# A change to a kernel

A Trainium2 kernel in raw Bass. Each change is traced through the code before it is run; then its result is given, and at the end why.

## The inputs

The reference program's inputs, by name, type and shape:

~~~text
r_numerical_input: float32 [1024, 13]
r_categorical_inputs: int32 [1024, 26]
L0_rec_emb_tables: float32 [26, 12500, 128]
L0_rec_bw0: float32 [512, 13]
L0_rec_bb0: float32 [512]
L0_rec_bw1: float32 [256, 512]
L0_rec_bb1: float32 [256]
L0_rec_bw2: float32 [128, 256]
L0_rec_bb2: float32 [128]
L0_rec_tw0: float32 [1024, 480]
L0_rec_tb0: float32 [1024]
L0_rec_tw1: float32 [1024, 1024]
L0_rec_tb1: float32 [1024]
L0_rec_tw2: float32 [512, 1024]
L0_rec_tb2: float32 [512]
L0_rec_tw3: float32 [256, 512]
L0_rec_tb3: float32 [256]
L0_rec_tw4: float32 [1, 256]
L0_rec_tb4: float32 [1]
~~~

## The kernel

This version passes the check below.

~~~python
from contextlib import ExitStack
import concourse.bass as bass
import concourse.mybir as mybir
F32 = mybir.dt.float32
F32R = mybir.dt.float32r
I32 = mybir.dt.int32
ALU = mybir.AluOpType
ACT = mybir.ActivationFunctionType
P = 128
B = 1024
TILES = B // P
GROUPS = TILES // 2
N = 2 * P
DENSE = 13
TABLES = 26
D = 128
BOT = (512, 256, 128)
TOP = (1024, 1024, 512, 256)
PAIRS = TABLES * (TABLES + 1) // 2
TOP_IN = D + PAIRS + 1
HALF = TABLES // 2
TURNS = (4, 3, 3, 3)
TURN0 = tuple(sum(TURNS[:q]) for q in range(4))
NT = 2 * len(TURNS)
SLOT = 32
QUAD = 4
QROWS = P // QUAD
SPANS = 4
SPAN = QROWS // SPANS
PER_BANK = 4
SMALL = 14
SMALL_HALF = SMALL // 2
def big_column(c, r):
    return 18 - r + 4 * c
def small_place():
    place = []
    for c in range(3):
        for r in range(4):
            j, at = 11 + r - 4 * c, 32 * r + big_column(c, r)
            place.append((j, c, at))
            if c == 2 and r < 2:
                place.append((2 - r, c, at + j))
    return place
SMALL_PLACE = small_place()
KCH = (4, 8, 8, 4)
STAGE = 1024
STAGES = 3
W_OFF = [sum(KCH[m] * TOP[m] for m in range(n)) for n in range(4)]
W_COLS = W_OFF[3] + KCH[3] * TOP[3]
LOADS = W_COLS // STAGE
BOT_BLOCKS = [(n, m) for n in range(3) for m in range(BOT[n] // P)]
TOP_BLOCKS = [(n, m) for n in range(4) for m in range(TOP[n] // P)]
HID = len(TOP_BLOCKS) - TOP[3] // P
NB = len(TOP_BLOCKS) + 1
BOT_PARTS = GROUPS
BOT_N = B // BOT_PARTS
BOT_NB = len(BOT_BLOCKS) * BOT_PARTS
PART0 = [0, 8, 16]
VECS = (4, 2, 1, 8, 8, 4, 2, 2)
V_BOT = (0, 4, 6)
V_TOP = (7, 15, 23, 27)
V_LAST = 29
def tile_units(d):
    return [("turn", d, c) for c in range(NT)] + [("dots", d, s) for s in range(SPANS)]
LEAD = 4
UNTIL = 0.65
def group_order(next_units, lead_units):
    cost = [KCH[n] for n, _ in TOP_BLOCKS]
    order = []
    done = 0
    placed = [0, 0]
    for i, c in enumerate(cost):
        order.append(("block", i))
        done += c / sum(cost)
        for n, (units, share) in enumerate(((next_units, done / UNTIL),
                                            (lead_units, (done - UNTIL) / (1 - UNTIL)))):
            due = max(0, min(len(units), int(len(units) * share + 1e-6)))
            order += units[placed[n]:due]
            placed[n] = max(due, placed[n])
        if i == HID - 1:
            order.append(("split",))
    return order + [("last",)]
PAIR_UNITS = tile_units(0) + tile_units(1)
ORDER = group_order(PAIR_UNITS[LEAD:], [("turn", 2, c) for c in range(LEAD)])
NEXT_LAST_ORDER = group_order(PAIR_UNITS[LEAD:], [])
LAST_ORDER = [("block", i) for i in range(len(TOP_BLOCKS))] + [("last",)]
def start_order():
    units = tile_units(0) + tile_units(1) + [("turn", 2, c) for c in range(LEAD)]
    blocks = [4, 2, 5, 1, 1, 5, 1, 2] + [0] * 8 + [4, 1, 2]
    order, w, b = [], 0, 0
    while units or w < LOADS:
        for _ in range(blocks.pop(0) if blocks else 0):
            order.append(("bottom", *divmod(b, len(BOT_BLOCKS))))
            b += 1
            if b > 3 and w < LOADS:
                order.append(("weights", w))
                w += 1
        if units:
            order.append(units.pop(0))
        if w < LOADS and b > 7:
            order.append(("weights", w))
            w += 1
    assert b == BOT_PARTS * len(BOT_BLOCKS)
    return order + [("split",)]
START_ORDER = start_order()
def build(nc, xT, idx, tables, bw0, bw1, bw2, w0, w1, w2, w3, vecs, last_bias, out):
    with ExitStack() as ctx:
        def sb(name, shape, dt, stack=ctx):
            return stack.enter_context(nc.sbuf_tensor(name, shape, dt))
        def sem(name):
            return ctx.enter_context(nc.semaphore(name))
        w_hi = sb("w_hi", [P, W_COLS], F32R)
        w_lo = sb("w_lo", [P, W_COLS], F32R)
        bottom = sb("bottom", [P, B], F32)
        ident = sb("ident", [P, P], F32)
        vec = sb("vec", [P, sum(VECS)], F32)
        bias4 = sb("bias4", [P, 1], F32)
        rows_of = sb("rows_of", [P, TILES * TABLES], I32)
        rows_now = sb("rows_now", [P, 2, TABLES], I32)
        gathered = sb("gathered", [P, HALF, D], F32)
        vT = sb("vT", [P, QROWS, QUAD, SLOT], F32)
        pairs = sb("pairs", [P, 3, 2, P], F32)
        relu = sb("relu", [P, 2, N], F32)
        y = sb("y", [P, TILES], F32)
        dots_j = sb("dots_j", [32 + SMALL_HALF, SMALL_HALF, P], F32)
        with ExitStack() as first:
            idx_raw = sb("idx_raw", [P, TILES * TABLES], I32, first)
            idx_wrap = sb("idx_wrap", [P, TILES * TABLES], I32, first)
            x_in = sb("x_in", [DENSE, B], F32, first)
            bw0_sb = sb("bw0_sb", [DENSE, BOT[0]], F32, first)
            bw1_sb = sb("bw1_sb", [P, BOT[0] // P, BOT[1]], F32, first)
            bw2_sb = sb("bw2_sb", [P, BOT[1] // P, BOT[2]], F32, first)
            hb0 = sb("hb0", [P, BOT[0] // P, BOT_N], F32, first)
            hb1 = sb("hb1", [P, BOT[1] // P, BOT_N], F32, first)
            stage = sb("stage", [P, STAGES, STAGE], F32, first)
        h_a = sb("h_a", [P, 8, 2, N], F32R)
        h_b = sb("h_b", [P, 8, 2, N], F32R)
        acc = ctx.enter_context(nc.psum_tensor("acc", [P, 2, 512], F32))
        turned = ctx.enter_context(nc.psum_tensor("turned", [P, 2, 512], F32))
        dots = ctx.enter_context(nc.psum_tensor("dots", [P, 2, 2, 512], F32))
        small_in = sem("small_in")
        idx_in = sem("idx_in")
        stage_in = [sem(f"stage_in{s}") for s in range(STAGES)]
        w_hi_done = sem("w_hi_done")
        w_lo_done = sem("w_lo_done")
        ident_zero = sem("ident_zero")
        ident_done = sem("ident_done")
        base_done = sem("base_done")
        idx_steps = sem("idx_steps")
        rows_copied = sem("rows_copied")
        rows_in = [sem(f"rows_in{q}") for q in range(len(TURNS))]
        part_free = sem("part_free")
        turn_done = sem("turn_done")
        vT_act = sem("vT_act")
        vT_dve = sem("vT_dve")
        vT_pads = sem("vT_pads")
        vT_bottom = sem("vT_bottom")
        span_done = sem("span_done")
        span_act = sem("span_act")
        span_dve = sem("span_dve")
        pairs_zero = sem("pairs_zero")
        pairs_in = sem("pairs_in")
        x_hi_done = sem("x_hi_done")
        x_lo_done = sem("x_lo_done")
        block_done = sem("block_done")
        block_read = sem("block_read")
        part_done = sem("part_done")
        y_out = sem("y_out")
        def w_part(w, n, k, m):
            at = W_OFF[n] + k * TOP[n] + m * P
            return w[:, at:at + P]
        def rows_of_group(g):
            return bass.ds(g * N, N)
        def layer_in(n):
            return (h_b, h_a, h_b, h_a)[n]
        def out_of(n):
            return (h_a, h_b, h_a)[n]
        block = ctx.enter_context(nc.Block())
        @block.sync
        def _(sp):
            sp.dma_start(idx_raw[:], idx).then_inc(idx_in, 16)
            sp.dma_start(x_in[:], xT).then_inc(small_in, 16)
            sp.dma_start(bw0_sb[:], bw0).then_inc(small_in, 16)
            sp.dma_start(vec[:], vecs).then_inc(small_in, 16)
            sp.dma_start(bw1_sb[:], bw1.rearrange("(k p) o -> p k o", p=P)).then_inc(small_in, 16)
            sp.dma_start(bw2_sb[:], bw2.rearrange("(k p) o -> p k o", p=P)).then_inc(small_in, 16)
            sp.dma_start(bias4[:], last_bias.to_broadcast([P, 1])).then_inc(small_in, 16)
            def load_weights(n):
                s = n % STAGES
                if n >= STAGES:
                    sp.wait_ge(w_lo_done, n - STAGES + 1)
                layer = max(m for m in range(4) if W_OFF[m] <= n * STAGE)
                src = (w0, w1, w2, w3)[layer]
                chunks = STAGE // TOP[layer]
                k = (n * STAGE - W_OFF[layer]) // TOP[layer]
                sp.dma_start(stage[:, s, :].rearrange("p (k o) -> p k o", k=chunks),
                             src[k * P:(k + chunks) * P, :].rearrange("(k p) o -> p k o", p=P)
                             ).then_inc(stage_in[s], 16)
            def move_pairs(t, d):
                sp.wait_ge(span_act, SPANS * (t + 1))
                sp.wait_ge(span_dve, SPANS * (t + 1))
                for j, c, at in SMALL_PLACE:
                    lower = j <= SMALL_HALF
                    sp.dma_start(pairs[at:at + j, c, d, :],
                                 dots_j[32 * lower:32 * lower + j, (j - 1) % SMALL_HALF, :]
                                 ).then_inc(pairs_in, 16)
            for n in range(LOADS):
                load_weights(n)
            with sp.Fori(0, GROUPS) as g:
                for d in range(2):
                    move_pairs(2 * g + d, d)
            sp.wait_ge(block_read, BOT_NB + NB * GROUPS)
            sp.dma_start(out.rearrange("(p t) o -> p (t o)", p=P), y[:]).then_inc(y_out, 16)
            sp.wait_ge(y_out, 16)
        @block.gpsimd
        def _(pool):
            nc.gpsimd.iota(rows_of[:], [[0, TILES], [tables.shape[0] // TABLES, TABLES]],
                           base=0, channel_multiplier=0).then_inc(base_done, 1)
            nc.gpsimd.memset(ident[:], 0.0).then_inc(ident_zero, 1)
            pool.wait_ge(ident_zero, 1)
            nc.gpsimd.affine_select(out=ident[:], in_=ident[:], compare_op=ALU.not_equal, fill=1.0, base=0,
                                    pattern=[[-1, P]], channel_multiplier=1).then_inc(ident_done, 1)
            def take_rows(t, d):
                nc.gpsimd.tensor_copy(rows_now[:, d, :], rows_of[:, bass.ds(t * TABLES, TABLES)]
                                      ).then_inc(rows_copied, 1)
            def gather(t, d, half, first_use=False):
                for q, n in enumerate(TURNS):
                    if not first_use:
                        pool.wait_ge(turn_done, NT * t + 4 * half + q - 3)
                        pool.sem_inc(part_free, 1)
                    for e in range(TURN0[q], TURN0[q] + n):
                        c = HALF * half + e
                        nc.gpsimd.indirect_dma_start(
                            gathered[:, e, :], None, tables,
                            bass.IndirectOffsetOnAxis(ap=rows_now[:, d, c:c + 1], axis=0)
                        ).then_inc(rows_in[q], 16)
            pool.wait_ge(idx_steps, 4)
            take_rows(0, 0)
            take_rows(1, 1)
            pool.wait_ge(rows_copied, 2)
            gather(0, 0, 0, first_use=True)
            gather(0, 0, 1)
            for half in range(2):
                gather(1, 1, half)
            with pool.Fori(1, TILES // 2) as k:
                for q, n in enumerate(TURNS):
                    pool.wait_ge(rows_in[q], 16 * n * 2 * 2 * k)
                for d in range(2):
                    take_rows(2 * k + d, d)
                pool.wait_ge(rows_copied, 2 * (k + 1))
                for d in range(2):
                    for half in range(2):
                        gather(2 * k + d, d, half)
        @block.tensor
        def _(pe):
            def products(out_ap, terms, done):
                for n, (lhsT, rhs) in enumerate(terms):
                    last = nc.tensor.matmul(out_ap, lhsT, rhs, start=(n == 0), stop=(n == len(terms) - 1))
                last.then_inc(done, 1)
            def bottom_block(h, i):
                n, m = BOT_BLOCKS[i]
                b = len(BOT_BLOCKS) * h + i
                if b >= 2:
                    pe.wait_ge(block_read, b - 1)
                if m == 0 and b > 0:
                    pe.wait_ge(block_read, b)
                o = slice(m * P, (m + 1) * P)
                if n == 0:
                    terms = [(bw0_sb[:, o], x_in[:, h * BOT_N:(h + 1) * BOT_N])]
                elif n == 1:
                    terms = [(bw1_sb[:, k, o], hb0[:, k, :]) for k in range(BOT[0] // P)]
                else:
                    terms = [(bw2_sb[:, k, o], hb1[:, k, :]) for k in range(BOT[1] // P)]
                products(acc[:, b % 2, 0:BOT_N], terms, block_done)
            def turn(t, c, first_use=False):
                q, half = c % 4, c // 4
                pe.wait_ge(rows_in[q], 16 * TURNS[q] * (2 * t + half + 1))
                if not first_use:
                    pe.wait_ge(vT_act if c % 2 else vT_dve, 4 * t + c // 2)
                for e in range(TURNS[q]):
                    last = nc.tensor.transpose(turned[:, c % 2, e * P:(e + 1) * P],
                                               gathered[:, TURN0[q] + e, :], ident[:])
                last.then_inc(turn_done, 1)
            def span(t, s, first_use=False):
                if s == 0:
                    pe.wait_ge(vT_act, 4 * (t + 1))
                    pe.wait_ge(vT_dve, 4 * (t + 1))
                    pe.wait_ge(vT_bottom, t + 1)
                if not first_use:
                    pe.wait_ge(span_act, SPANS * t + s - 1)
                    pe.wait_ge(span_dve, SPANS * t + s - 1)
                for e in range(SPAN):
                    a = SPAN * s + e
                    at = (e % PER_BANK) * QUAD * TABLES
                    last = nc.tensor.matmul(dots[:, s % 2, e // PER_BANK, at:at + QUAD * TABLES],
                                            vT[:, a].rearrange("p q n -> p (q n)"), vT[:, a, :, 1:TABLES + 1],
                                            start=True, stop=True)
                last.then_inc(span_done, 1)
            def top_block(g, i):
                n, m = TOP_BLOCKS[i]
                pe.wait_ge(block_read, BOT_NB + NB * g + i - 1)
                h = layer_in(n)
                for k in range(KCH[n]):
                    if m == 0 and n == 0 and k < 2:
                        pe.wait_ge(x_lo_done, 2 * g + k + 1)
                    if m == 0 and n > 0:
                        pe.wait_ge(part_done, HID * g + PART0[n - 1] + k + 1)
                    for f, (w, part) in enumerate(((w_hi, 0), (w_hi, 1), (w_lo, 0))):
                        last = nc.tensor.matmul(acc[:, i % 2, 0:N], w_part(w, n, k, m), h[:, k, part, 0:N],
                                                start=(k == 0 and f == 0), stop=(k == KCH[n] - 1 and f == 2))
                last.then_inc(block_done, 1)
            def last_layer(g):
                pe.wait_ge(block_read, BOT_NB + NB * g + NB - 1)
                for d in range(2):
                    for k in range(TOP[3] // P):
                        last = nc.tensor.matmul(acc[:, 1, d:d + 1], relu[:, k, d * P:(d + 1) * P],
                                                vec[:, V_LAST + k:V_LAST + k + 1],
                                                start=(k == 0), stop=(k == TOP[3] // P - 1))
                last.then_inc(block_done, 1)
            pe.wait_ge(small_in, 16 * 6)
            pe.wait_ge(ident_done, 1)
            pe.wait_ge(vT_pads, 1)
            for step in START_ORDER:
                if step[0] == "bottom":
                    bottom_block(*step[1:])
                if step[0] == "turn":
                    turn(step[1], step[2], first_use=(step[1] == 0 and step[2] < 2))
                if step[0] == "dots":
                    span(step[1], step[2], first_use=(step[1] == 0 and step[2] < 2))
            pe.wait_ge(w_lo_done, LOADS)
            def run_group(order, g, t):
                for step in order:
                    if step[0] == "turn":
                        turn(t + step[1], step[2])
                    if step[0] == "dots":
                        span(t + step[1], step[2])
                    if step[0] == "block":
                        top_block(g, step[1])
                    if step[0] == "last":
                        last_layer(g)
            with pe.Fori(0, GROUPS - 2) as g:
                run_group(ORDER, g, 2 * g + 2)
            run_group(NEXT_LAST_ORDER, GROUPS - 2, TILES - 2)
            run_group(LAST_ORDER, GROUPS - 1, TILES)
        def copy_turn(engine_copy, t, c):
            q, half = c % 4, c // 4
            first_slot = 1 + HALF * half + TURN0[q]
            return engine_copy(vT[:, :, :, first_slot:first_slot + TURNS[q]].rearrange("p a q n -> p n q a"),
                               turned[:, c % 2, 0:TURNS[q] * P].rearrange("p (n q a) -> p n q a", q=QUAD, a=QROWS))
        def dots_of(g, rows, s, columns):
            return dots[32 * g:32 * g + rows, s % 2, :, 0:PER_BANK * QUAD * TABLES].rearrange(
                "p b (a q j) -> p b a q j", a=PER_BANK, q=QUAD)[:, :, :, g, columns]
        def copy_big(engine_copy, s, g, r, d):
            rows = big_column(2, r)
            b0 = g * QROWS + s * SPAN
            dst = pairs[32 * r:32 * r + rows, :, d, b0:b0 + SPAN].rearrange("p c (b a) -> p b a c", a=PER_BANK)
            return engine_copy(dst, dots_of(g, rows, s, slice(big_column(0, r) - 1, rows, 4)))
        def copy_small(engine_copy, s, g, lower):
            rows = SMALL_HALF if lower else SMALL
            b0 = g * QROWS + s * SPAN
            first = 0 if lower else SMALL_HALF
            dst = dots_j[32 * lower:32 * lower + rows, :, b0:b0 + SPAN].rearrange("p j (b a) -> p b a j", a=PER_BANK)
            return engine_copy(dst, dots_of(g, rows, s, slice(first, first + SMALL_HALF)))
        SPAN_ACT = (0,)
        SPAN_DVE = (1, 2, 3)
        def copy_span(engine_copy, s, quadrants, d):
            for g in quadrants:
                for lower in (True, False):
                    copy_small(engine_copy, s, g, lower)
                for r in range(4):
                    last = copy_big(engine_copy, s, g, r, d)
            return last
        @block.scalar
        def _(act):
            def bottom_block(h, i):
                n, m = BOT_BLOCKS[i]
                b = len(BOT_BLOCKS) * h + i
                act.wait_ge(block_done, b + 1)
                dst = bottom[:, h * BOT_N:(h + 1) * BOT_N] if n == 2 else (hb0, hb1)[n][:, m, :]
                nc.scalar.activation(dst, acc[:, b % 2, 0:BOT_N], ACT.Relu,
                                     bias=vec[:, V_BOT[n] + m:V_BOT[n] + m + 1]).then_inc(block_read, 1)
            def weights_high(n):
                act.wait_ge(stage_in[n % STAGES], 16 * (n // STAGES + 1))
                nc.scalar.copy(w_hi[:, n * STAGE:(n + 1) * STAGE], stage[:, n % STAGES, :]
                               ).then_inc(w_hi_done, 1)
            def turn(t, c):
                if c == NT - 1:
                    act.wait_ge(turn_done, NT * t + c + 1)
                    nc.scalar.copy(vT[:, :, :, 0].rearrange("p a q -> p q a"),
                                   bottom[:, bass.ds(t * P, P)].rearrange("p (q a) -> p q a", q=QUAD)
                                   ).then_inc(vT_bottom, 1)
                if c % 2:
                    act.wait_ge(turn_done, NT * t + c + 1)
                    copy_turn(nc.scalar.copy, t, c).then_inc(vT_act, 1)
            def span(t, s, d, first_use=False):
                if s == 0 and not first_use:
                    act.wait_ge(pairs_in, 16 * SMALL * t)
                    if not isinstance(t, int):
                        act.wait_ge(x_lo_done, t - d)
                act.wait_ge(span_done, SPANS * t + s + 1)
                copy_span(nc.scalar.copy, s, SPAN_ACT, d).then_inc(span_act, 1)
            def split_input(g):
                nc.scalar.copy(h_b[:, 0, 0, 0:N], bottom[:, rows_of_group(g)]).then_inc(x_hi_done, 1)
                act.wait_ge(pairs_in, 16 * SMALL * 2 * (g + 1))
                act.wait_ge(span_dve, SPANS * 2 * (g + 1))
                nc.scalar.copy(h_b[:, 1:4, 0, 0:N], pairs[:].rearrange("p c d b -> p c (d b)")).then_inc(x_hi_done, 1)
            def top_block(g, i):
                n, m = TOP_BLOCKS[i]
                bias = vec[:, V_TOP[n] + m:V_TOP[n] + m + 1]
                act.wait_ge(block_done, BOT_NB + NB * g + i + 1)
                if i < HID:
                    if i >= 2:
                        act.wait_ge(part_done, HID * g + i - 1)
                    nc.scalar.activation(relu[:, i % 2, 0:N], acc[:, i % 2, 0:N], ACT.Relu, bias=bias)
                    nc.scalar.activation(out_of(n)[:, m, 0, 0:N], acc[:, i % 2, 0:N], ACT.Relu, bias=bias
                                         ).then_inc(block_read, 1)
                else:
                    act.wait_ge(part_done, HID * g + min(i - 1, HID))
                    nc.scalar.activation(relu[:, i % 2, 0:N], acc[:, i % 2, 0:N], ACT.Relu, bias=bias
                                         ).then_inc(block_read, 1)
            def last_layer(g):
                act.wait_ge(block_done, BOT_NB + NB * (g + 1))
                nc.scalar.activation(y[:, bass.ds(2 * g, 2)], acc[:, 1, 0:2], ACT.Identity,
                                     bias=bias4[:, 0:1]).then_inc(block_read, 1)
            act.wait_ge(small_in, 16 * 6)
            for step in START_ORDER:
                if step[0] == "bottom":
                    bottom_block(*step[1:])
                if step[0] == "weights":
                    weights_high(step[1])
                if step[0] == "turn":
                    if step[1:] == (0, NT - 1):
                        act.wait_ge(block_read, len(BOT_BLOCKS))
                    turn(*step[1:])
                if step[0] == "dots":
                    if step[1:] == (0, 0):
                        act.wait_ge(pairs_zero, 1)
                    span(step[1], step[2], step[1], first_use=(step[1] == 0))
                if step[0] == "split":
                    act.wait_ge(block_read, BOT_NB)
                    act.wait_ge(w_lo_done, LOADS)
                    split_input(0)
            def run_group(order, g, t):
                for step in order:
                    if step[0] == "turn":
                        turn(t + step[1], step[2])
                    if step[0] == "dots":
                        span(t + step[1], step[2], step[1])
                    if step[0] == "split":
                        split_input(g + 1)
                    if step[0] == "block":
                        top_block(g, step[1])
                    if step[0] == "last":
                        last_layer(g)
            with act.Fori(0, GROUPS - 2) as g:
                run_group(ORDER, g, 2 * g + 2)
            run_group(NEXT_LAST_ORDER, GROUPS - 2, TILES - 2)
            run_group(LAST_ORDER, GROUPS - 1, TILES)
        @block.vector
        def _(dve):
            def low_part(out_ap, whole, high, done):
                nc.vector.tensor_tensor(out_ap, whole, high.bitcast(F32), ALU.subtract).then_inc(done, 1)
            def weights_low(n):
                cols = slice(n * STAGE, (n + 1) * STAGE)
                dve.wait_ge(w_hi_done, n + 1)
                low_part(w_lo[:, cols], stage[:, n % STAGES, :], w_hi[:, cols], w_lo_done)
            def turn(t, c):
                if c % 2 == 0:
                    dve.wait_ge(turn_done, NT * t + c + 1)
                    copy_turn(nc.vector.tensor_copy, t, c).then_inc(vT_dve, 1)
            def span(t, s, d, first_use=False):
                if s == 0 and not first_use:
                    dve.wait_ge(pairs_in, 16 * SMALL * t)
                    if not isinstance(t, int):
                        dve.wait_ge(x_lo_done, t - d)
                dve.wait_ge(span_done, SPANS * t + s + 1)
                copy_span(nc.vector.tensor_copy, s, SPAN_DVE, d).then_inc(span_dve, 1)
            def split_input(g):
                dve.wait_ge(x_hi_done, 2 * g + 1)
                low_part(h_b[:, 0, 1, 0:N], bottom[:, rows_of_group(g)], h_b[:, 0, 0, 0:N], x_lo_done)
                dve.wait_ge(x_hi_done, 2 * g + 2)
                low_part(h_b[:, 1:4, 1, 0:N], pairs[:].rearrange("p c d b -> p c (d b)"), h_b[:, 1:4, 0, 0:N], x_lo_done)
            def top_block(g, i):
                if i < HID:
                    n, m = TOP_BLOCKS[i]
                    h = out_of(n)
                    dve.wait_ge(block_read, BOT_NB + NB * g + i + 1)
                    low_part(h[:, m, 1, 0:N], relu[:, i % 2, 0:N], h[:, m, 0, 0:N], part_done)
            vocab = tables.shape[0] // TABLES
            dve.wait_ge(idx_in, 16)
            nc.vector.tensor_scalar(idx_wrap[:], idx_raw[:], 0, vocab, ALU.is_lt, ALU.mult).then_inc(idx_steps, 1)
            dve.wait_ge(idx_steps, 1)
            nc.vector.tensor_tensor(idx_wrap[:], idx_raw[:], idx_wrap[:], ALU.add).then_inc(idx_steps, 1)
            dve.wait_ge(idx_steps, 2)
            nc.vector.tensor_scalar(idx_raw[:], idx_wrap[:], 0, vocab - 1, ALU.max, ALU.min).then_inc(idx_steps, 1)
            dve.wait_ge(idx_steps, 3)
            dve.wait_ge(base_done, 1)
            nc.vector.tensor_tensor(rows_of[:], rows_of[:], idx_raw[:], ALU.add).then_inc(idx_steps, 1)
            nc.vector.memset(vT[:, :, :, TABLES + 1:SLOT], 0.0).then_inc(vT_pads, 1)
            nc.vector.memset(pairs[:], 0.0).then_inc(pairs_zero, 1)
            for step in START_ORDER:
                if step[0] == "weights":
                    weights_low(step[1])
                if step[0] == "turn":
                    turn(*step[1:])
                if step[0] == "dots":
                    if step[1:] == (0, 0):
                        dve.wait_ge(pairs_zero, 1)
                    span(step[1], step[2], step[1], first_use=(step[1] == 0))
                if step[0] == "split":
                    split_input(0)
            def run_group(order, g, t):
                for step in order:
                    if step[0] == "turn":
                        turn(t + step[1], step[2])
                    if step[0] == "dots":
                        span(t + step[1], step[2], step[1])
                    if step[0] == "split":
                        split_input(g + 1)
                    if step[0] == "block":
                        top_block(g, step[1])
            with dve.Fori(0, GROUPS - 2) as g:
                run_group(ORDER, g, 2 * g + 2)
            run_group(NEXT_LAST_ORDER, GROUPS - 2, TILES - 2)
            run_group(LAST_ORDER, GROUPS - 1, TILES)
def kernel(**inputs):
    import numpy as np
    import concourse.bacc as bacc
    from concourse.bass_utils import run_bass_kernel_spmd as run
    a = {k.removeprefix("L0_rec_"): np.asarray(v) for k, v in inputs.items()}
    def by_block(v):
        return v.reshape(-1, P).T
    xT = a["r_numerical_input"].reshape(P, TILES, DENSE).transpose(2, 1, 0).reshape(DENSE, B)
    idx = a["r_categorical_inputs"].reshape(P, TILES * TABLES)
    vecs = np.concatenate([by_block(a[k]) for k in ("bb0", "bb1", "bb2", "tb0", "tb1", "tb2", "tb3")]
                          + [by_block(a["tw4"].reshape(-1))], axis=1)
    pair = np.full((3, P), -1)
    for c in range(3):
        for r in range(4):
            j = big_column(c, r)
            pair[c, 32 * r:32 * r + j] = D + j * (j - 1) // 2 + np.arange(j)
    for j, c, at in SMALL_PLACE:
        pair[c, at:at + j] = D + j * (j - 1) // 2 + np.arange(j)
    pair[np.unravel_index(np.argmin(pair), pair.shape)] = TOP_IN - 1
    feature = np.concatenate([np.arange(D), pair.reshape(-1)])
    w0 = np.zeros((feature.size, TOP[0]), a["tw0"].dtype)
    w0[feature >= 0] = a["tw0"].T[feature[feature >= 0]]
    arrays = {
        "xT": xT, "idx": idx, "tables": a["emb_tables"].reshape(-1, D),
        "bw0": a["bw0"].T, "bw1": a["bw1"].T, "bw2": a["bw2"].T,
        "w0": w0, "w1": a["tw1"].T, "w2": a["tw2"].T, "w3": a["tw3"].T,
        "vecs": vecs, "last_bias": a["tb4"].reshape(1, 1),
    }
    arrays = {k: np.ascontiguousarray(v) for k, v in arrays.items()}
    nc = bacc.Bacc("TRN2", target_bir_lowering=False, num_devices=1)
    args = [nc.dram_tensor(k, v.shape, mybir.dt.from_np(v.dtype), kind="ExternalInput").ap()
            for k, v in arrays.items()]
    out = nc.dram_tensor("out", (B, 1), F32, kind="ExternalOutput").ap()
    build(nc, *args, out)
    return run(nc, [arrays], core_ids=[0]).results[0]["out"]
~~~

## The check

Each version is built for the chip and then run in the instruction-level simulator with its race detector on. The run must end, and the outputs must be finite and agree with the reference within bounds. A version can fail by a data race, a semaphore race, a deadlock, NaN or inf, wrong values, a read of memory that it has not written, or a refusal by the build. The simulator fills memory that was never written with NaN and refuses most reads of bytes that still belong to an earlier tile. The race detector takes semaphore waits and drains, with what follows from them, as order. Queue order serves between TensorE's matmuls and transposes, except in the row-tile case below; on another engine it does not order a compute instruction's write after an earlier compute instruction's read, whatever the distance. It also counts as data races, when nothing orders them, two engines on one PSUM bank and 32-partition quadrant, reads included; two matmuls from different row tiles of one tiling mode into one bank and quadrant; and two Pool instructions in which different Q7 cores both read or both write the same 16 partitions, the cores being counted from each operand's start partition. A wait on an engine's compute instruction covers its earlier compute instructions. Most reads of SBUF or PSUM bytes last written under another tensor's name are refused, padding included.

## Change 1, to the kernel above

~~~diff
--- before.py
+++ after.py
@@ -85,22 +85,20 @@
 NEXT_LAST_ORDER = group_order(PAIR_UNITS[LEAD:], [])
 LAST_ORDER = [("block", i) for i in range(len(TOP_BLOCKS))] + [("last",)]
 def start_order():
-    units = tile_units(0) + tile_units(1) + [("turn", 2, c) for c in range(LEAD)]
-    blocks = [4, 2, 5, 1, 1, 5, 1, 2] + [0] * 8 + [4, 1, 2]
-    order, w, b = [], 0, 0
-    while units or w < LOADS:
-        for _ in range(blocks.pop(0) if blocks else 0):
+    first, second = tile_units(0), tile_units(1)
+    units = first[:NT]
+    for s in range(SPANS):
+        units += [first[NT + s], second[s]]
+    units += second[SPANS:] + [("turn", 2, c) for c in range(LEAD)]
+    blocks = [4, 2, 5, 1, 2, 4, 1, 2] + [0] * 8 + [4, 1, 1, 1] + [0] * (SPANS + LEAD)
+    order, b = [], 0
+    for n, unit in enumerate(units):
+        for _ in range(blocks[n]):
             order.append(("bottom", *divmod(b, len(BOT_BLOCKS))))
             b += 1
-            if b > 3 and w < LOADS:
-                order.append(("weights", w))
-                w += 1
-        if units:
-            order.append(units.pop(0))
-        if w < LOADS and b > 7:
-            order.append(("weights", w))
-            w += 1
-    assert b == BOT_PARTS * len(BOT_BLOCKS)
+        order.append(unit)
+        if n < LOADS:
+            order.append(("weights", n))
     return order + [("split",)]
 START_ORDER = start_order()
 def build(nc, xT, idx, tables, bw0, bw1, bw2, w0, w1, w2, w3, vecs, last_bias, out):
@@ -204,9 +202,12 @@
                     sp.dma_start(pairs[at:at + j, c, d, :],
                                  dots_j[32 * lower:32 * lower + j, (j - 1) % SMALL_HALF, :]
                                  ).then_inc(pairs_in, 16)
-            for n in range(LOADS):
+            for n in range(LOADS - 1):
                 load_weights(n)
-            with sp.Fori(0, GROUPS) as g:
+            move_pairs(0, 0)
+            load_weights(LOADS - 1)
+            move_pairs(1, 1)
+            with sp.Fori(1, GROUPS) as g:
                 for d in range(2):
                     move_pairs(2 * g + d, d)
             sp.wait_ge(block_read, BOT_NB + NB * GROUPS)
~~~

### Trace

1. Hunks, in order.
 - `start_order`: the unit list is rebuilt. Tile 0's eight turns come first, then `first[NT + s], second[s]` alternate for four s, then `second[SPANS:]` and four turns of tile 2. `blocks` is re-spread, and weights become one per unit while `n < LOADS`. It touches the order in which PE, ACT and DVE use `acc`, `turned`, `dots`, `vT`, `stage`, `w_hi`, `w_lo`, `pairs` and `dots_j`.
 - Sync queue: `load_weights` runs 0..LOADS-2, then `move_pairs(0, 0)`, the last load and `move_pairs(1, 1)`. The loop starts at 1. It touches `stage_in`, `w_lo_done`, `pairs_in`, `span_act` and `span_dve`.

2. Constants. W_COLS = 4·1024 + 8·1024 + 8·512 + 4·256 = 17408, so LOADS = 17. NT = 8, SPANS = 4, LEAD = 4, and there are 7 bottom blocks in each of 4 parts, 28 in all. Units: 8 + 8 + 8 + 4 = 28. `blocks` has 8 + 8 + 4 + 8 = 28 entries, so `blocks[n]` never runs out. Its sum is 21 + 7 = 28, so every bottom block is issued once. Weights 0..16 follow units 0..16. Counts agree.

3. The unit order in full: 0–7 are turn(0,0..7); 8 dots(0,0); 9 turn(1,0); 10 dots(0,1); 11 turn(1,1); 12 dots(0,2); 13 turn(1,2); 14 dots(0,3); 15 turn(1,3); 16–19 turn(1,4..7); 20–23 dots(1,0..3); 24–27 turn(2,0..3). The turns stay in ascending order, so counts of `turn_done` keep their meaning.

4. Question: can the sync queue lock up, since load 16 now stands behind `move_pairs(0, 0)`? That move needs `span_act` and `span_dve` at 4, so it needs dots(0,3), unit 14. Before it ACT and DVE handle weights 0..13, all loaded by earlier DMAs in the queue. Load 15 waits `w_lo_done` 13, which weights 0..12 give. Weights 16 is consumed after unit 16, later than unit 14. Load 16 waits `w_lo_done` 14, also met by then. No cycle arises here.

5. Question: does dots(1,0) get its pairs? On ACT and DVE `first_use` is false for t = 1, so both wait `pairs_in` at 16·14·1 = 224. The fourteen DMAs of `move_pairs(0, 0)` give exactly that, and `move_pairs(1, 1)` waits spans at 8, after it. The loop from g = 1 then handles tiles 2..7, so no tile is moved twice.

6. Question: do the bottom blocks still meet their readers? The entries put 21 blocks ahead of unit 7, while turn(0,7) on ACT needs `block_read` at 7. PE, ACT and DVE walk one shared list, so each block is issued on ACT in the place corresponding to PE's. PE's `block_read` waits of b−1, and b at a layer start, are in the unchanged helper and close on ACT's preceding blocks.

7. Question: is `gathered` refilled safely? The pool queue waits `turn_done` at NT·t + 4·half + q − 3. For t = 1, half 0, q = 0 this is 5, meaning turn(0,4), the previous user of that part, is done. turn(1,0) is the ninth turn and waits `rows_in[0]` at 16·4·3 = 192. Moving it after dots(0,0) does not alter these relations.

8. Question: what protects `vT`, now that tile 1's turns sit among tile 0's spans? It is declared `vT = sb("vT", [P, QROWS, QUAD, SLOT], F32)`: one copy, with no tile dimension. `copy_turn` writes `vT[:, :, :, first_slot:first_slot + TURNS[q]]`, so each turn's copy covers all 32 rows a. `span` reads `vT[:, a]` for a = 8s..8s+7, the stationary operand over all 32 slots and the moving operand over slots 1..26. Thus turn(1,0)'s copy (slots 1..4, every a) overlaps the reads of every span of tile 0.

9. Waits around the copy of turn(1,0), on DVE: `dve.wait_ge(turn_done, NT * t + c + 1)`, which is 9. PE raises it on the last transpose of turn(1,0), unit 9. Since a wait on this transpose covers PE's earlier compute instructions, this orders the copy after dots(0,0) only. PE next issues dots(0,1), unit 10. For s = 1 of tile 0, `first_use` is true, and s is not 0, so PE meets no wait at all before matmuls on `vT[:, 8..15]`.

10. Could some other edge order the DVE copy against dots(0,1)? The copy would have to follow `span_done` of 2, but DVE waits that only in `span(0, 1)`, after turn(1,0) in its own list. The other way round, PE would have to wait `vT_dve` at 5; it does so only before turn(1,2), unit 13. Between the turn(1,0) transposes and unit 13, `vT` is therefore read by PE and written by DVE with nothing between them. In the old list, turn(1,0) followed dots(0,3), and the same `turn_done` wait covered all four spans.

11. The rest of the pattern. dots(0,2) waits `span_act` and `span_dve` at 1, both raised for dots(0,0), which on DVE precedes the copy of turn(1,0); that read is also unordered with it. dots(0,3) waits `span_dve` at 2, which DVE raises after that copy, so it surely reads tile 1's slots 1..4 in place of tile 0's. Values would be wrong too, even were every race ignored. The ACT copy of turn(1,1) into slots 5..7 likewise overlaps dots(0,2) without order.

12. Question: do the interleaved turns add a PSUM conflict? `turned` and `dots` are different tensors, [P, 2, 512] and [P, 2, 2, 512] in F32, so each `turned` index is one whole 2 KiB bank and `dots` has four of its own. turn(1,0) waits `vT_dve` at 4, after DVE's last read of bank 0 of `turned`. dots(0,2) waits both copies of dots(0,0). Those banks are kept apart.

13. Question: might a hang come first? turn(1,2) on PE needs `vT_dve` at 5 from DVE's turn(1,0), which needs only `turn_done` at 9 and earlier list items. turn(1,3) needs `vT_act` at 5 from ACT's turn(1,1). Both are earlier in the shared list, so progress continues.

14. Weighing. The counts, the DMA reordering, the gathers and the PSUM banks hold. The single `vT` does not: DVE's copy of turn(1,0) and PE's reads in dots(0,1) touch the same bytes with no semaphore path either way, on every schedule. Wrong values from dots(0,3) follow later and reach the outputs only at the end. The forecast is a data race on `vT`, reported before any comparison of outputs.

Verdict before the run: it fails with a data race (chance of passing: 2 in 100).

### Result

The version failed with a data race.

~~~text
RaceCondition: Single-core race (core 0)
WRITE(vT) without proper synchronization with prior op READ(vT) which is PE instruction #81, but this WRITE is only synchronized with PE instructions through #80.
Prior Instruction I-755 :  PE Matmult out=[dt.float32@dots_set+1024:[[2048, 128], [1, 104]]] in=[dt.float32@vT_set+1025:[[4096, 128], [32, 4], [1, 26]], dt.float32@vT_set+1024:[[4096, 128], [1, 128]]] start_tensor_calc=True stop_tensor_calc=True tile_size=(128, 128) tile_position=(0, 0) 
Current Instruction I-3604 : DVE TensorCopy wait:S[turn_done]>=9 out=[dt.float32@vT_set+1:[[4096, 128], [1, 4], [32, 4], [128, 32]]] in=[dt.float32@turned_set:[[1024, 128], [1, 512]]]  update:S[vT_dve]++1
~~~

## Trying a fix

Steps 8 to 10 found this: DVE's I-3604 waits `turn_done` 9, reaching PE instruction #80, not the `vT` read of `dots(0,1)`, #81. Tile 1's turns must follow all tile 0's spans; a second 16 KiB `vT` exceeds SBUF, so only the alternating order goes.

~~~diff
--- before.py
+++ after.py
@@ -87,8 +87,5 @@
 def start_order():
     first, second = tile_units(0), tile_units(1)
-    units = first[:NT]
-    for s in range(SPANS):
-        units += [first[NT + s], second[s]]
-    units += second[SPANS:] + [("turn", 2, c) for c in range(LEAD)]
+    units = first + second + [("turn", 2, c) for c in range(LEAD)]
     blocks = [4, 2, 5, 1, 2, 4, 1, 2] + [0] * 8 + [4, 1, 1, 1] + [0] * (SPANS + LEAD)
     order, b = [], 0
~~~

With `dots(0,3)` before `turn(1,0)`, `turn_done` 9 covers every tile 0 read of `vT`. The list still has 28 units, matching `blocks`. The risk is the kept sync order: `move_pairs(0, 0)` needs unit 11, load 15 needs weights 0 to 12, and load 16 is first used after unit 16, so no cycle appears. `dots(1,0)` at unit 20 still gets `pairs_in` 224. A hidden second fault is possible but unlikely. Chance of passing: 94 in 100.

The patched version passed the check.

The run confirms that the race on `vT` is gone and that the kept hunks work together; no run tested any of them alone, and the patched version was not run on a chip. The patch cures the fault by moving the overwrite behind the last read, with no added wait. It gives up the alternation of tile 1's turns with tile 0's spans. The moved `move_pairs` calls and the re-spread blocks and weights stay.

## Why change 1 failed

The deciding rule is that a wait on an engine's compute instruction covers that instruction and the engine's earlier compute instructions, not its later ones; it comes from the check and the message. Before the change, list order put tile 1's first turn after tile 0's last span, so the turn's own wait protected `vT`. A chip would be harmed: the Trainium skill's architecture page calls unsynchronised access to the same memory by independent engines a real hazard.

The trace in hindsight. The forecast was right. Steps 8 to 10 decided it, and they hold. The second fault, of step 11 (dots(0,3) reading tile 1's slots), was not shown by a run; it is absent from the patched version, where every turn of tile 1 follows dots(0,3). That version keeps the moved `move_pairs` calls and the re-spread weights and passes, which settles the doubts of steps 4 and 5 about the sync queue and `pairs_in` for its own unit order; for the failing order they rest on the code.

To carry over. When a shared issue order interleaves the next tile's producer steps with the current tile's consumer steps, check whether the buffer between them has one copy. If it has, check that the overwrite is ordered after the last read of the old values in the bytes it overwrites, and not only after the reads issued before the instruction it waits for.
